# A change to a kernel

A Trainium2 kernel in raw Bass. Each change is traced through the code before it is run; then its result is given, and at the end why.

## The kernel

This version passes the check below. Parts that the changes do not touch are left out, as marked.

~~~python
from contextlib import ExitStack
import concourse.bass as bass
from concourse import mybir
F32 = mybir.dt.float32
BF16 = mybir.dt.bfloat16
I32 = mybir.dt.int32
F16 = mybir.dt.float16
ALU = mybir.AluOpType
ACT = mybir.ActivationFunctionType
AX = mybir.AxisListType.X
P = 128
N = 3125
D = 256
NT = -(-N // P)
NP = NT * P
TAIL_ROWS = N - (NT - 1) * P
GT = 5
NG = NT // GT
# ... lines 19 to 55 left out
        self.eng, self.sem, self.base, self.n, self.start = eng, sem, 0, 0, 0
    def inc(self, ins):
        ins.then_inc(self.sem, 1)
        self.n += 1
    def wait(self):
        if not (isinstance(self.base, int) and self.base + self.n == 0):
            self.eng.wait_ge(self.sem, self.base + self.n)
    def seq(self, ins):
        self.inc(ins)
        self.wait()
# ... lines 66 to 72 left out
def loop(eng, trips, body, first=0):
    body(first)
    if trips > first + 1:
        with eng.Fori(first + 1, trips) as i:
            body(i)
def zero(i):
    return isinstance(i, int) and i == 0
def row(tile, t):
    return tile[:, bass.ds(t, 1), :].rearrange("p a d -> p (a d)")
def table_rows(tab):
    return tab.rearrange("(t p) f -> p t f", p=P)
def kernel_body(nc, x, src, dst, edge_weight, g0_w1, g0_w2, g0_gamma, g0_beta, f0_wgat,
# ... lines 85 to 93 left out
        ctx = ExitStack()
# ... lines 95 to 101 left out
        def sb(name, shape, dt=F32):
            return ctx.enter_context(nc.sbuf_tensor(name + tag, shape, dt))
        def ps(name, shape, dt=F32):
            return ctx.enter_context(nc.psum_tensor(name + tag, shape, dt))
        def sem(name):
            own_sems.append(nc.alloc_semaphore(name=name + tag))
            return own_sems[-1]
        return ctx, sb, ps, sem
    def keep_sb(ctx, name, shape, dt=F32):
        return ctx.enter_context(nc.sbuf_tensor(name, shape, dt))
# ... lines 112 to 121 left out
    with top:
        weights_in, blank = top.enter_context(nc.semaphore("weights_in")), top.enter_context(nc.semaphore("blank"))
        X = keep_sb(top, "X", [P, NT, D])
        ident = keep_sb(top, "ident", [P, P])
# ... lines 126 to 130 left out
        eps_col = keep_sb(top, "eps_col", [P, 1])
        xn_tab = dram("xn_tab", [NP, D])
# ... lines 133 to 141 left out
        kv_tab = dram("kv_tab", [NP, 2 * D])
# ... lines 143 to 150 left out
                    def _(pool):
                        nc.gpsimd.iota(ii[:, :], pattern=[[1, P]], base=0, channel_multiplier=0).then_inc(iotas, 1)
                        nc.gpsimd.iota(ip[:, :], pattern=[[0, 1]], base=0, channel_multiplier=1).then_inc(iotas, 1)
# ... lines 154 to 164 left out
        def items_phase(srcI, dlI, wI, tile_row, key_rows, nbrU, dlN, tile_u, goal_rows, zeros, XN, xn_table):
            ctx, sb, ps, sem = phase()
            with ctx:
                W = 3
# ... lines 169 to 174 left out
                passed, tp = sb("passed", [P, 4, NT - 1]), sb("tp", [P, 4])
# ... lines 176 to 190 left out
                st, mv = sb("st", [P, NT, 6]), sb("mv", [P, NT, 2])
                sd, rs = sb("sd", [P, NT]), sb("rs", [P, NT])
                x_in = [sem(f"x_in{g}") for g in range(NG)]
                row_st, stats, rooted, inverse, normed, stored = (sem(n) for n in ("row_st", "stats", "rooted", "inverse", "normed", "stored"))
# ... lines 195 to 201 left out
                with nc.Block() as block:
# ... lines 203 to 212 left out
                        def root(g):
                            act.wait_ge(stats, (g + 1) * GT)
                            a.activation(sd[:, group(g)], mv[:, group(g), 1], ACT.Sqrt, bias=eps_col[:, :]).then_inc(rooted, 1)
# ... lines 216 to 250 left out
                        def statistics(g):
                            dve.wait_ge(x_in[g], 16 * (1 + (g == NG - 1)))
                            for t in range(g * GT, (g + 1) * GT):
                                v.bn_stats(st[:, t, :], X[:, t, :]).then_inc(row_st, 1)
                            for t in range(g * GT, (g + 1) * GT):
                                dve.wait_ge(row_st, t + 1)
                                v.bn_aggr(mv[:, t, :], st[:, t, :]).then_inc(stats, 1)
                        def norm(g):
                            dve.wait_ge(rooted, g + 1)
                            v.reciprocal(rs[:, group(g)], sd[:, group(g)]).then_inc(inverse, 1)
                            dve.wait_ge(inverse, g + 1)
                            for t in range(g * GT, (g + 1) * GT):
                                v.tensor_scalar(XN[:, t, :], X[:, t, :], mv[:, t, 0:1], rs[:, t:t + 1], ALU.subtract, ALU.mult).then_inc(normed, 1)
# ... lines 264 to 354 left out
                    def _(pe):
                        pe.wait_ge(below_t, 1)
                        nc.tensor.matmul(psS[:, NT:2 * NT - 1], odds[:, :], under_t[:, :], start=True, stop=True)
                        nc.tensor.matmul(psS[:, 0:NT - 1], ones[:, :], under_t[:, :], start=True, stop=True).then_inc(summed, 1)
# ... lines 359 to 379 left out
                        ins.then_inc(units, 1)
                        pe.wait_ge(goals, 1)
# ... lines 382 to 538 stand in the diff
            c.seq(v.tensor_scalar(pen[:, :], keep[:, :], 1.0, BIG, ALU.subtract, ALU.mult))
            c.seq(v.tensor_tensor(tmp[:, 0:1], dstf[:, NJ - 1:NJ], nextf[:, :], ALU.is_equal))
            c.seq(v.scalar_tensor_tensor(cont[:, :], dstf[:, NJ - 1:NJ], 1.0, tmp[:, 0:1], ALU.add, ALU.mult))
            c.seq(v.tensor_scalar(cont[:, :], cont[:, :], 1.0, None, ALU.subtract))
        def sort_start_phase(key_dram, pay_dram, key, lo, hi, carried):
            E, T, J, W = E2, NJ2, J2, 2
            payloads = [pay_dram]
            outer, osb, _, osem = phase()
            with outer:
                B = -(-T // P)
                TB = T // B
# ... lines 550 to 553 left out
                def load_block():
                    ctx, sb, ps, sem = phase()
                    with ctx:
                        raw = [sb(f"raw{n}", [P, B, P], I32) for n in range(W)]
                        rawf = [sb(f"rawf{n}", [P, B, P]) for n in range(W)]
                        psT = ps("psT", [P, 2, 512])
                        halves, r_in, floats, turned, copied, k_out = (sem(n) for n in ("halves", "r_in", "floats", "turned", "copied", "k_out"))
                        row16, nil16, lowi = sb("row16", [P, 2, B, P], F16), sb("nil16", [MORE, P], F16), sb("lowi", [P, B, P], I32)
                        n_in, drained = [0], sem("drained")
                        with nc.Block() as block:
# ... lines 564 to 577 left out
                            def _(dve):
# ... lines 579 to 581 left out
                                for n, dr in enumerate([key_dram] + payloads):
                                    i0 = raw[n][0:TB, :, :] if dr.dtype == I32 else raw[n][:, :, :].bitcast(F32)[0:TB, :, :]
# ... lines 584 to 624 left out
        def gnn0_phase(srcI, dlI, wI, tile_row, key_rows, XN, tile_u, goal_rows, H, gam, bet,
                       keyC, lo, hi, carried, first, endrow, none_row, firstrow, pay_out):
            ctx, sb, ps, sem = phase()
            with ctx:
# ... lines 629 to 636 left out
                T = NJ2
# ... lines 638 to 646 left out
                hot_row, hot_col = sb("hot_row", [P, 2, JS, P], F16), sb("hot_col", [P, 2, JS, T], F16)
                junk1, junk2 = sb("junk1", [P, JS, 2, NH]), sb("junk2", [P, JS, P], BF16)
                psP, psH, psL = ps("psP", [P, 512]), ps("psH", [P, 512]), ps("psL", [P, 512])
# ... lines 650 to 663 left out
                spot = sb("spot", [P, 2, GI], I32)
# ... lines 665 to 1025 left out
            hot_row, hot_col = sb("hot_row", [P, NT, P], BF16), sb("hot_col", [P, NT, T], BF16)
# ... lines 1027 to 1035 left out
            def _(pool):
                nc.gpsimd.iota(iota_i[:, :], pattern=[[1, T]], base=0, channel_multiplier=0).then_inc(iotas, 1)
# ... lines 1038 to 1097 left out
                st, mv = sb("st", [P, NT, 6]), sb("mv", [P, NT, 2])
                sd, rs = sb("sd", [P, NT]), sb("rs", [P, NT])
                xn, wp = sb("xn", [P, 2, GT, D]), sb("wp", [P, 2, PN])
# ... lines 1101 to 1103 left out
                chain, added, turned, columns, mm1, ev1, counted = (sem(n) for n in ("chain", "added", "turned", "columns", "mm1", "ev1", "counted"))
                col_var, col_sd, scaled, tanhs, mm2, resid = (sem(n) for n in ("col_var", "col_sd", "scaled", "tanhs", "mm2", "resid"))
                row_st, stats, rooted, inverse, normed, x_turned, laid, projected, evacuated, wp_in = (
                    sem(n) for n in ("row_st", "stats", "rooted", "inverse", "normed", "x_turned", "laid", "projected", "evacuated", "wp_in"))
# ... lines 1108 to 1173 left out
                        def evacuate(g):
                            for t in tiles(g):
                                dve.wait_ge(projected, t + 1)
                                v.tensor_copy(sink[:, t, 0:PN], ps1[:, t % 2, 0:PN]).then_inc(evacuated, 1)
# ... lines 1178 to 1253 left out
                        def lay_sums(g):
                            if g >= 2:
                                act.wait_ge(mm1, 2 * (g - 1))
                            for t in tiles(g):
                                act.wait_ge(turned, t + 1)
                                a.copy(NXT[:, g % 2, :, t % GT * P:(t % GT + 1) * P], psT[:, t % 2, 0:D].rearrange("p (k c) -> p k c", k=2)).then_inc(columns, 1)
# ... lines 1260 to 1269 left out
                        def root(g):
                            act.wait_ge(stats, (g + 1) * GT)
                            a.activation(sd[:, group(g)], mv[:, group(g), 1], ACT.Sqrt, bias=eps_col[:, :]).then_inc(rooted, 1)
                        def lay_rows(g):
                            for t in tiles(g):
                                act.wait_ge(x_turned, t + 1)
                                a.copy(XNT[:, g, :, t % GT * P:(t % GT + 1) * P], psT[:, t % 2, 0:D].rearrange("p (k c) -> p k c", k=2)).then_inc(laid, 1)
# ... lines 1277 to 1295 left out
        E0, FF0 = f0_w1.shape[0], f0_w1.shape[2]
# ... lines 1297 to 1332 left out
                hT, Ye = sb("hT", [P, 2, FC0, GT * P]), sb("Ye", [P, 2, GT, D])
# ... lines 1334 to 1694 left out
        def add_experts_phase(G, table, w_dram, bias, kv, Qs):
            ctx, sb, ps, sem = phase()
            with ctx:
                PN, KN = 3 * D, 2 * D
                Y = sb("Y", [P, 2, E0, GT, D])
                b2s, gS, gT = sb("b2s", [E0, D]), sb("gS", [P, NT, E0]), sb("gT", [E0, NT, P])
                shift = sb("shift", [P, 3, GT, D])
                st, mv = sb("st", [P, NT, 6]), sb("mv", [P, NT, 2])
                sd, rs = sb("sd", [P, NT]), sb("rs", [P, NT])
                xn, xt = sb("xn", [P, 2, GT, D]), sb("xt", [P, 2, 2, GT * P])
                wp, bb, pr = sb("wp", [P, 2, PN]), sb("bb", [P, PN]), sb("pr", [P, 2, GT, KN])
                psT, psP, psA = ps("psT", [P, 2, 512]), ps("psP", [P, 2, 1024]), ps("psA", [P, 2, 512])
                y_in = [sem("y_in0"), sem("y_in1")]
                stored, kv_stored = [sem("stored0"), sem("stored1")], [sem("kv_stored0"), sem("kv_stored1")]
                b2_in, w_in, gates, gates_t, gates_s, biased, shifted, weighed, summed, row_st, stats = (
                    sem(n) for n in ("b2_in", "w_in", "gates", "gates_t", "gates_s", "biased", "shifted", "weighed", "summed", "row_st", "stats"))
                rooted, inverse, normed, turned, columns, projected, evacuated = (
                    sem(n) for n in ("rooted", "inverse", "normed", "turned", "columns", "projected", "evacuated"))
# ... lines 1713 to 1716 left out
                with nc.Block() as block:
# ... lines 1718 to 1840 left out
                    def _(act):
# ... lines 1842 to 1847 left out
                        def root(g):
                            act.wait_ge(stats, (g + 1) * GT)
                            a.activation(sd[:, group(g)], mv[:, group(g), 1], ACT.Sqrt, bias=eps_col[:, :]).then_inc(rooted, 1)
                        def lay_rows(g):
                            for t in tiles(g):
                                act.wait_ge(turned, t + 1)
                                if g >= 2:
                                    act.wait_ge(projected, t - 2 * GT + 1)
                                a.copy(xt[:, g % 2, :, t % GT * P:(t % GT + 1) * P], psT[:, t % 2, 0:D].rearrange("p (k c) -> p k c", k=2)).then_inc(columns, 1)
# ... lines 1857 to 1870 left out
        def gate_phase(SC, E, G, chosen=None, weight=None):
            ctx, sb, ps, sem = phase()
            with ctx:
# ... lines 1874 to 1876 left out
                arg, exped, chain = sem("arg"), sem("exped"), sem("chain")
# ... lines 1878 to 1905 left out
                    def _(act):
                        act.wait_ge(arg, 1)
                        a.activation(e2[:, :], e2[:, :], ACT.Exp).then_inc(exped, 1)
        E3, FF3 = f1_w1.shape[0], f1_w1.shape[2]
        FC3 = FF3 // P
        MAX_BLOCKS = (2 * N + E3 * (P - 1)) // P
# ... lines 1912 to 1918 stand in the diff
            with ctx:
                both, tot, cum, S = (sb(n, [P, E, NT]) for n in ("both", "tot", "cum", "S"))
                psI, psTot, psV = ps("psI", [P, 512]), ps("psTot", [P, 512]), ps("psV", [P, 512])
                valid, pad_row, k128 = sb("valid", [P, 1]), sb("pad_row", [P, 2]), sb("k128", [P, NT])
                cnt, blocks, last, off = (sb(n, [P, E]) for n in ("cnt", "blocks", "last", "off"))
# ... lines 1924 to 1932 stand in the diff
                b1r, psB = sb("b1r", [E * FC3, P]), ps("psB", [P, 512])
                b1_in, b1_turned, b1_out = sem("b1_in"), sem("b1_turned"), sem("b1_out")
                with nc.Block() as block:
                    @block.sync
                    def _(sp):
                        sp.dma_start(b1r[:, :], f1_b1.rearrange("e (c p) -> (e c) p", p=P)).then_inc(b1_in, 16)
                    @block.scalar
                    def _(act):
                        act.wait_ge(b1_turned, 1)
                        a.copy(b1T[:, :], psB[:, 0:E * FC3]).then_inc(b1_out, 1)
                    @block.tensor
                    def _(pe):
                        pe.wait_ge(marked, 1)
                        nc.tensor.matmul(psTot[:, 0:E * NT], ones[:, :], flat(both[:, :, :]), start=True, stop=True)
                        nc.tensor.matmul(psI[:, 0:E * NT], upper[:, :], flat(both[:, :, :]), start=True, stop=True).then_inc(summed, 1)
                        pe.wait_ge(b1_in, 16)
                        nc.tensor.transpose(psB[:, 0:E * FC3], b1r[:, :], ident[0:E * FC3, 0:E * FC3]).then_inc(b1_turned, 1)
# ... lines 1950 to 1956 left out
                    def _(dve):
# ... lines 1958 to 2006 left out
                        c.seq(v.tensor_scalar(block_expert[:, :], bf[:, :], float(E - 1), None, ALU.min))
                        dve.wait_ge(joined, NG)
                        c.seq(v.tensor_copy(named[:, :], psV[:, 0:KB]))
                        c.inc(v.tensor_scalar(second[:, :], named[:, :], float(NP), -float(NP), ALU.is_gt, ALU.mult))
                        c.seq(v.scalar_tensor_tensor(stray[:, :], named[:, :], 0.5, own_row[:, :], ALU.is_lt, ALU.mult))
# ... lines 2012 to 2027 stand in the diff
                def after(eng, sem_, value):
                    if not isinstance(value, int) or value > 0:
# ... lines 2030 to 2032 left out
                with nc.Block() as block:
                    @block.gpsimd
                    def _(pool):
                        def gather(k):
                            pool.indirect_dma_start(out=xb[:, k % S, :], out_offset=None, in_=xn_tab,
                                                    in_offset=bass.IndirectOffsetOnAxis(ap=token_of[:, k:k + 1], axis=0)).then_inc(x_in[k % S], 16)
                        for k in range(S):
                            gather(k)
                        for k in range(KB):
                            if k + S < KB:
                                pool.wait_ge(turned, k + 1)
                                gather(k + S)
                            pool.wait_ge(rows_read, k + 1)
                            pool.indirect_dma_start(out=y_tab, out_offset=bass.IndirectOffsetOnAxis(ap=place_of[:, k:k + 1], axis=0),
                                                    in_=yb[:, k % S, :], in_offset=None).then_inc(y_out[k % S], 16)
# ... lines 2048 to 2050 left out
                    def _(sp):
                        sp.dma_start(bet[:, :], f1_beta.partition_broadcast(P)).then_inc(beta_in, 16)
                        sp.dma_start(b2s[:, :, :].rearrange("p e d -> p (e d)"), f1_b2.rearrange("e d -> (e d)").partition_broadcast(P)).then_inc(b2_in, 16)
                    @block.tensor
                    def _(pe):
                        def turn(k, s, i):
# ... lines 2057 to 2081 left out
                        def body(i):
# ... lines 2083 to 2101 left out
                        def body(i):
                            for s in range(S):
                                if there(S * i + s + 1):
                                    relu(S * i + s + 1, (s + 1) % S)
# ... lines 2106 to 2144 left out
                st, mv, sd, rs = sb("st", [P, NT, 6]), sb("mv", [P, NT, 2]), sb("sd", [P, NT]), sb("rs", [P, NT])
# ... lines 2146 to 2219 left out
        def attention_phase(nbrU, dlN, tile_u, Qs, acc):
# ... lines 2221 to 2223 left out
            QU = 4
# ... lines 2225 to 2228 left out
            with ctx:
# ... lines 2230 to 2232 left out
                S, ex = sb("S", [P, 2, GI, H]), sb("ex", [P, 2, GI, H])
                pen, gate = sb("pen", [P, 2, PW]), sb("gate", [1, 2, 2, H, GI + 1])
                F, R, M, A, E = (sb(n, [P, P]) for n in ("F", "R", "M", "A", "E"))
# ... lines 2236 to 2253 left out
                with nc.Block() as block:
# ... lines 2255 to 2296 left out
                        def products(b, k):
                            s, u, q = k // HP, k % HP * QU, RING * b + k
                            hold(dve, kv_in[k], 16 * QU * (b + 1))
                            hold(dve, expanded, q + 1)
                            v.tensor_tensor(KV[:, s, u:u + QU, 0:D], KV[:, s, u:u + QU, 0:D], psQ[:, k % 2, :].rearrange("p (x d) -> p x d", d=D),
                                            ALU.mult).then_inc(q_read, 1)
# ... lines 2303 to 2477 left out
                        def body(b):
                            for k in range(RING):
                                step(b, k)
# ... lines 2481 to 2484 left out
                    def _(act):
# ... lines 2486 to 2523 left out
                        def sums(b, k):
# ... lines 2525 to 2529 left out
                            a.copy(msg[:, k % 2, :, :, DH], ex[:, s, u:u + QU, :]).then_inc(dens, 1)
# ... lines 2531 to 2548 left out
                        def body(b):
                            for k in range(RING):
                                step(b, k)
# ... lines 2552 to 2627 stand in the diff
                pen2 = keep_sb(f_ctx, "pen2", [P, NJ2])
                cont2 = keep_sb(f_ctx, "cont2", [P, 1])
                end2 = keep_sb(f_ctx, "end2", [P, NT], I32)
                first2 = keep_sb(f_ctx, "first2", [P, NT], I32)
                h_ctx = ExitStack()
                with h_ctx:
# ... lines 2634 to 2648 left out
                    XNT0 = keep_sb(r_ctx, "XNT0", [P, NG, 2, GT * P])
                    b1T0 = keep_sb(r_ctx, "b1T0", [P, E0 * FC0])
# ... lines 2651 to 2666 stand in the diff
                token_of = keep_sb(w_ctx, "token_of", [P, MAX_BLOCKS], I32)
                place_of = keep_sb(w_ctx, "place_of", [P, MAX_BLOCKS], I32)
                b1T1 = keep_sb(w_ctx, "b1T1", [P, E3 * FC3])
                W1r = keep_sb(w_ctx, "W1r", [P, 2, E3, FF3])
                W2r = keep_sb(w_ctx, "W2r", [P, FC3, E3, D])
                r_ctx = ExitStack()
# ... lines 2673 to 2682 stand in the diff
        'L0_ffn_W1', 'L0_ffn_b1', 'L0_ffn_W2', 'L0_ffn_b2', 'L0_ffn_edge_index', 'L1_gnn_W_qkv', 'L1_gnn_b_qkv',
        'L1_gnn_W_out', 'L1_gnn_b_out', 'L1_ffn_gate_w', 'L1_ffn_gate_b', 'L1_ffn_w1', 'L1_ffn_b1', 'L1_ffn_w2',
        'L1_ffn_b2', 'L1_ffn_gamma', 'L1_ffn_beta']
def kernel(**inputs):
# ... lines 2687 to 2692 left out
    for name in _INS:
        arr = _np.ascontiguousarray(inputs[name])
        arrays[f"in_{name}_dram"] = arr
        args.append(nc.dram_tensor(f"in_{name}_dram", arr.shape, _mybir.dt.from_np(arr.dtype), kind="ExternalInput").ap())
# ... lines 2697 to 2700 left out
~~~

## The check

Each version is built for the chip and then run in the instruction-level simulator with its race detector on. The run must end, and the outputs must be finite and agree with the reference within bounds. A version can fail by a data race, a semaphore race, a deadlock, NaN or inf, wrong values, a read of memory that it has not written, or a refusal by the build. The simulator fills memory that was never written with NaN and refuses most reads of bytes that still belong to an earlier tile.

## Change 1, to the kernel above

~~~diff
--- before.py
+++ after.py
@@ -382,157 +382,6 @@
                         for b in range(4):
                             ins = nc.tensor.transpose(psU[0:IU, b * P:(b + 1) * P], goal[:, b * IU:(b + 1) * IU], ident[:, :])
                         ins.then_inc(goals_t, 1)
-        def norm_phase(table=None, rows_keep=None, cols_keep=None, project=None, q_keep=None, fetch=None):
-            ctx, sb, ps, sem = phase()
-            with ctx:
-                turn = cols_keep is not None or project is not None
-                st, mv = sb("st", [P, NT, 6]), sb("mv", [P, NT, 2])
-                sd, rs = sb("sd", [P, NT]), sb("rs", [P, NT])
-                xn = rows_keep if rows_keep is not None else sb("xn", [P, 2 * GT, D])
-                stats, rooted, chain, normed = (sem(n) for n in ("stats", "rooted", "chain", "normed"))
-                stored = [sem("stored0"), sem("stored1")]
-                row_at = lambda t: t if rows_keep is not None else t % (2 * GT)
-                if turn:
-                    turned, columns = sem("turned"), sem("columns")
-                    psT = ps("psT", [P, 2, 512])
-                    xt = cols_keep if cols_keep is not None else sb("xt", [P, 2, 2, GT * P])
-                    group_at = lambda g: g if cols_keep is not None else g % 2
-                to_tables = False
-                if project:
-                    w_dram, PN, bias, sink = project
-                    w_in, projected, evacuated = sem("w_in"), sem("projected"), sem("evacuated")
-                    p_stored = [sem("p_stored0"), sem("p_stored1")]
-                    wp = sb("wp", [P, 2, PN])
-                    psP = ps("psP", [P, 2, 512 * -(-PN // 512)])
-                    bb = sb("bb", [P, PN])
-                    to_tables = isinstance(sink, list)
-                    if to_tables:
-                        Q0 = D if q_keep is not None else 0
-                        pr = sb("pr", [P, 2 * GT, PN - Q0])
-                    cuts = [(0, PN, 0)] if PN <= 512 else [(0, 256, 0), (256, PN, 512)]
-                    n_w = 16 * (1 + (bias is not None))
-                tiles = lambda g: range(g * GT, (g + 1) * GT)
-                with nc.Block() as block:
-                    @block.sync
-                    def _(sp):
-                        if project:
-                            sp.dma_start(wp[:, :, :], w_dram.rearrange("(k p) n -> p k n", p=P)).then_inc(w_in, 16)
-                            if bias is not None:
-                                sp.dma_start(bb[:, :], bias.partition_broadcast(P)).then_inc(w_in, 16)
-                        def store_projected(g):
-                            sp.wait_ge(evacuated, (g + 1) * GT)
-                            for tab, a0, w in sink:
-                                sp.dma_start(table_rows(tab)[:, g * GT:(g + 1) * GT, :], pr[:, g % 2 * GT:(g % 2 + 1) * GT, a0:a0 + w]).then_inc(p_stored[g % 2], 16)
-                        for g in range(NG):
-                            if table is not None:
-                                a0 = row_at(g * GT)
-                                sp.wait_ge(normed, (g + 1) * GT)
-                                sp.dma_start(table_rows(table)[:, g * GT:(g + 1) * GT, :], xn[:, a0:a0 + GT, :]).then_inc(stored[g % 2], 16)
-                            if to_tables and g:
-                                store_projected(g - 1)
-                        if to_tables:
-                            store_projected(NG - 1)
-                            for s in range(2):
-                                sp.wait_ge(p_stored[s], 16 * len(sink) * ((NG + 1 - s) // 2))
-                        if table is not None:
-                            for s in range(2):
-                                sp.wait_ge(stored[s], 16 * ((NG + 1 - s) // 2))
-                    @block.vector
-                    def _(dve):
-                        c = Count(dve, chain)
-                        def statistics(g):
-                            for t in tiles(g):
-                                c.inc(v.bn_stats(st[:, t, :], X[:, t, :]))
-                            c.wait()
-                            for t in tiles(g):
-                                ins = v.bn_aggr(mv[:, t, :], st[:, t, :])
-                            ins.then_inc(stats, 1)
-                        def evacuate(g):
-                            for t in tiles(g):
-                                dve.wait_ge(projected, t + 1)
-                                if to_tables and g >= 2 and t == g * GT:
-                                    dve.wait_ge(p_stored[g % 2], 16 * len(sink) * (g // 2))
-                                for a0, a1, spot in cuts:
-                                    if to_tables and a0 < Q0:
-                                        o = q_keep[:, t, :]
-                                    else:
-                                        o = pr[:, t % (2 * GT), a0 - Q0:a1 - Q0] if to_tables else sink[:, t, a0:a1]
-                                    i0 = psP[:, t % 2, spot:spot + a1 - a0]
-                                    ins = v.tensor_tensor(o, i0, bb[:, a0:a1], ALU.add) if bias is not None else v.tensor_copy(o, i0)
-                                ins.then_inc(evacuated, 1)
-                        statistics(0)
-                        for g in range(NG):
-                            if g + 1 < NG:
-                                statistics(g + 1)
-                            dve.wait_ge(rooted, g + 1)
-                            c.seq(v.reciprocal(rs[:, g * GT:(g + 1) * GT], sd[:, g * GT:(g + 1) * GT]))
-                            if rows_keep is None and g >= 2:
-                                if turn:
-                                    dve.wait_ge(turned, (g - 1) * GT)
-                                if table is not None:
-                                    dve.wait_ge(stored[g % 2], 16 * (g // 2))
-                            for t in tiles(g):
-                                v.tensor_scalar(xn[:, row_at(t), :], X[:, t, :], mv[:, t, 0:1], rs[:, t:t + 1], ALU.subtract, ALU.mult).then_inc(normed, 1)
-                            if project and g:
-                                if g == 1:
-                                    dve.wait_ge(w_in, n_w)
-                                evacuate(g - 1)
-                        if project:
-                            evacuate(NG - 1)
-                    @block.scalar
-                    def _(act):
-                        pieces = []
-                        if fetch is not None:
-                            Wu, Wd = fetch
-                            half = E3 // 2
-                            pieces = [(Wu[:, c, h * half:(h + 1) * half, :], f1_w1[h * half:(h + 1) * half, c * P:(c + 1) * P, :].rearrange("e p f -> p e f"))
-                                      for h in range(2) for c in range(2)]
-                            pieces += [(Wd[:, f, :, :], f1_w2[:, f * P:(f + 1) * P, :].rearrange("e p d -> p e d")) for f in range(FC3)]
-                        def root(g):
-                            act.wait_ge(stats, g + 1)
-                            a.activation(sd[:, g * GT:(g + 1) * GT], mv[:, g * GT:(g + 1) * GT, 1], ACT.Sqrt, bias=eps_col[:, :]).then_inc(rooted, 1)
-                        def lay(g):
-                            for t in tiles(g):
-                                act.wait_ge(turned, t + 1)
-                                if cols_keep is None and g >= 2:
-                                    act.wait_ge(projected, t - 2 * GT + 1)
-                                a.copy(xt[:, group_at(g), :, t % GT * P:(t % GT + 1) * P], psT[:, t % 2, 0:D].rearrange("p (k c) -> p k c", k=2)).then_inc(columns, 1)
-                        root(0)
-                        for g in range(NG):
-                            if g + 1 < NG:
-                                root(g + 1)
-                            if turn:
-                                lay(g)
-                            for tile, dr in pieces[2 * g:2 * g + 2]:
-                                act.dma_start(tile, dr).then_inc(weights_in, 16)
-                    @block.tensor
-                    def _(pe):
-                        def turn_rows(g):
-                            for t in tiles(g):
-                                pe.wait_ge(normed, t + 1)
-                                if t >= 2:
-                                    pe.wait_ge(columns, t - 1)
-                                nc.tensor.transpose(psT[:, t % 2, 0:P], xn[:, row_at(t), 0:P], ident[:, :])
-                                nc.tensor.transpose(psT[:, t % 2, P:D], xn[:, row_at(t), P:D], ident[:, :]).then_inc(turned, 1)
-                        def products(g):
-                            for t in tiles(g):
-                                pe.wait_ge(columns, t + 1)
-                                if t >= 2:
-                                    pe.wait_ge(evacuated, t - 1)
-                                for a0, a1, spot in cuts:
-                                    for k in range(2):
-                                        ins = nc.tensor.matmul(psP[:, t % 2, spot:spot + a1 - a0], xt[:, group_at(g), k, t % GT * P:(t % GT + 1) * P],
-                                                               wp[:, k, a0:a1], start=(k == 0), stop=(k == 1))
-                                ins.then_inc(projected, 1)
-                        if turn:
-                            turn_rows(0)
-                            if project:
-                                pe.wait_ge(w_in, n_w)
-                            for g in range(NG):
-                                if g + 1 < NG:
-                                    turn_rows(g + 1)
-                                if project:
-                                    products(g)
         def run_flags(dve, c, dstf, nextf, NJ, keep, pen, cont, tmp):
             c.seq(v.memset(keep[:, 0:1], 0.0))
             c.seq(v.tensor_tensor(keep[:, 1:NJ], dstf[:, 1:NJ], dstf[:, 0:NJ - 1], ALU.is_equal))
@@ -1912,7 +1761,7 @@
         SLOTS = 4
         assert MAX_BLOCKS % SLOTS == 0
         y_tab = dram("y_tab", [2 * NP + MAX_BLOCKS * P, D])
-        def dispatch_phase(chosen, token_of, place_of, block_expert, b1T):
+        def dispatch_phase(chosen, token_of, place_of, block_expert, b1T, room):
             E, KB = E3, MAX_BLOCKS
             HB = 2 * GT
             ctx, sb, ps, sem = phase()
@@ -1924,9 +1773,15 @@
                 pf, pos, pick = sb("pf", [P, 2, NT]), sb("pos", [P, 2, NT], I32), sb("pick", [P, NT, E])
                 parti, part = sb("parti", [P, 2, 2, NT], I32), sb("part", [P, 2, 2, NT])
                 name = sb("name", [P, 2, NT])
-                hot_row, hot_col = sb("hot_row", [P, 2, HB, P]), sb("hot_col", [P, 2, HB, KB])
+                cut, space = [0], room[:, :, :].rearrange("p t f -> p (t f)")
+                def within(n):
+                    cut[0] += n
+                    return space[:, cut[0] - n:cut[0]]
+                hot_row = within(2 * HB * P).rearrange("p (s u e) -> p s u e", s=2, e=P)
+                hot_col = within(2 * HB * KB).rearrange("p (s u k) -> p s u k", s=2, k=KB)
+                passed = within(KB * E).rearrange("p (k e) -> p k e", e=E)
                 second, named, own_row, stray = sb("second", [P, KB]), sb("named", [P, KB]), sb("own_row", [P, KB]), sb("stray", [P, KB])
-                passed, bf = sb("passed", [P, KB, E]), sb("bf", [P, KB])
+                bf = sb("bf", [P, KB])
                 chain, marked, summed, hots, joined = (sem(n) for n in ("chain", "marked", "summed", "hots", "joined"))
                 flat = lambda t: t.rearrange("p e t -> p (e t)")
                 over_t = lambda t: t.unsqueeze(2).broadcast_to([P, E, NT])
@@ -2012,16 +1867,21 @@
                         c.inc(v.scalar_tensor_tensor(second[:, :], named[:, :], -1.0, second[:, :], ALU.add, ALU.add))
                         c.seq(v.scalar_tensor_tensor(place_of[:, :], named[:, :], -1.0, stray[:, :], ALU.add, ALU.add))
                         c.seq(v.tensor_scalar(token_of[:, :], second[:, :], 0.0, None, ALU.max))
-        def sparse_experts_phase(block_expert, token_of, place_of, W1r, W2r, b1T):
+        def sparse_experts_phase(block_expert, token_of, place_of, W1r, W2r, b1T, room):
             KB, S = MAX_BLOCKS, SLOTS
             PASSES = KB // S
             ctx, sb, ps, sem = phase()
             with ctx:
-                xb, xT, w1c = sb("xb", [P, S, D]), sb("xT", [P, 2, 2, P]), sb("w1c", [P, 2, 2, FF3])
-                hT, yb = sb("hT", [P, 2, FC3, P]), sb("yb", [P, S, D])
-                b2s = sb("b2s", [P, E3, D])
+                cut, space = [0], room[:, :, :].rearrange("p t f -> p (t f)")
+                def within(n):
+                    cut[0] += n * D
+                    return space[:, cut[0] - n * D:cut[0]].rearrange("p (n d) -> p n d", d=D)
+                xb, yb, b2s = within(S), within(S), within(E3)
+                bet = space[:, cut[0]:cut[0] + D]
+                xT, w1c = sb("xT", [P, 2, 2, P]), sb("w1c", [P, 2, 2, FF3])
+                hT = sb("hT", [P, 2, FC3, P])
                 psX, psH, psY = ps("psX", [P, 2, 512]), ps("psH", [P, 2, 512]), ps("psY", [P, 2, 512])
-                bet, beta_in, b2_in, shifted = sb("bet", [P, D]), sem("beta_in"), sem("b2_in"), sem("shifted")
+                beta_in, b2_in, shifted = sem("beta_in"), sem("b2_in"), sem("shifted")
                 x_in, y_out = [sem(f"x_in{s}") for s in range(S)], [sem(f"y_out{s}") for s in range(S)]
                 turned, columns, w1_copied, hidden, acted, rows_out, rows_read = (
                     sem(n) for n in ("turned", "columns", "w1_copied", "hidden", "acted", "rows_out", "rows_read"))
@@ -2552,76 +2412,183 @@
                         loop(act, TRIPS, body)
                         for k in range(LAG):
                             step(TRIPS, k, False)
-        def out_phase(agg):
+        def finish_phase(agg, SC, W1r, W2r):
             H, DH = 8, 32
+            E = E3
             ctx, sb, ps, sem = phase()
             with ctx:
-                XNR = sb("XNR", [P, NT, D])
-                wo, bo = sb("wo", [P, 2, D]), sb("bo", [P, D])
-                u, ut = sb("u", [P, GT, D]), sb("ut", [P, 2, GT, P])
-                psT, psO = ps("psT", [P, 2, 512]), ps("psO", [P, 2, 512])
-                w_in, summed, turned, columns, done, added, chain = (sem(n) for n in ("w_in", "summed", "turned", "columns", "done", "added", "chain"))
+                store = W2r[:, :, :, :].rearrange("p f e d -> p (f e d)")
+                ring = lambda n: store[:, n * 2 * GT * D:(n + 1) * 2 * GT * D].rearrange("p (s t d) -> p s t d", s=2, d=D)
+                XNR, u, ut, xn, xt = (ring(n) for n in range(5))
+                wo, bo, wp, bb = sb("wo", [P, 2, D]), sb("bo", [P, D]), sb("wp", [P, 2, E]), sb("bb", [P, E])
+                st, mv = sb("st", [P, NT, 6]), sb("mv", [P, NT, 2])
+                sd, rs = sb("sd", [P, NT]), sb("rs", [P, NT])
+                psT, psO, psX, psP = ps("psT", [P, 2, 512]), ps("psO", [P, 3, 512]), ps("psX", [P, 2, 512]), ps("psP", [P, 512])
+                bo_in, w_in, wp_in = sem("bo_in"), sem("w_in"), sem("wp_in")
+                xr_in, stored = [sem("xr_in0"), sem("xr_in1")], [sem("stored0"), sem("stored1")]
+                shifted, summed, turned, columns, done, added, row_st, stats = (
+                    sem(n) for n in ("shifted", "summed", "turned", "columns", "done", "added", "row_st", "stats"))
+                rooted, inverse, normed, xturned, xcolumns, projected, logits = (
+                    sem(n) for n in ("rooted", "inverse", "normed", "xturned", "xcolumns", "projected", "logits"))
+                tiles = lambda g: range(g * GT, (g + 1) * GT)
+                group = lambda g: slice(g * GT, (g + 1) * GT)
                 with nc.Block() as block:
                     @block.sync
                     def _(sp):
+                        def rows(g):
+                            sp.dma_start(XNR[:, g % 2, :, :], table_rows(xn_tab)[:, group(g), :]).then_inc(xr_in[g % 2], 16)
+                        rows(0)
                         sp.dma_start(wo[:, :, :], g1_wout.rearrange("(k p) n -> p k n", p=P)).then_inc(w_in, 16)
-                        sp.dma_start(bo[:, :], g1_bout.partition_broadcast(P)).then_inc(w_in, 16)
-                        sp.dma_start(XNR[:, :, :], table_rows(xn_tab)).then_inc(w_in, 16)
+                        sp.dma_start(bo[:, :], g1_bout.partition_broadcast(P)).then_inc(bo_in, 16)
+                        rows(1)
+                        sp.dma_start(wp[:, :, :], f1_gw.rearrange("(k p) n -> p k n", p=P)).then_inc(wp_in, 16)
+                        sp.dma_start(bb[:, :], f1_gb.partition_broadcast(P)).then_inc(wp_in, 16)
+                        for g in range(2, NG):
+                            sp.wait_ge(summed, (g - 1) * GT)
+                            rows(g)
+                        for g in range(NG):
+                            sp.wait_ge(normed, (g + 1) * GT)
+                            sp.dma_start(table_rows(xn_tab)[:, group(g), :], xn[:, g % 2, :, :]).then_inc(stored[g % 2], 16)
+                        for s in range(2):
+                            sp.wait_ge(stored[s], 16 * ((NG + 1 - s) // 2))
+                    @block.gpsimd
+                    def _(pool):
+                        pool.wait_ge(bo_in, 16)
+                        for g in range(NG):
+                            nc.gpsimd.tensor_tensor(X[:, group(g), :], X[:, group(g), :], bo[:, :].unsqueeze(1).broadcast_to([P, GT, D]), ALU.add).then_inc(shifted, 1)
                     @block.vector
                     def _(dve):
-                        dve.wait_ge(w_in, 48)
-                        def body(g):
-                            if not zero(g):
-                                hold(dve, turned, g * GT)
-                            for s in range(GT):
-                                t = g * GT + s
-                                v.tensor_tensor(u[:, s, :].rearrange("p (c h) -> p c h", h=H), row(agg, t).rearrange("p (h c) -> p c h", h=H)[:, 0:DH, :],
-                                                row(XNR, t).rearrange("p (c h) -> p c h", h=H), ALU.add).then_inc(summed, 1)
-                            for s in range(GT):
-                                t = g * GT + s
-                                v.tensor_tensor(row(X, t), row(X, t), bo[:, :], ALU.add).then_inc(chain, 1)
-                            for s in range(GT):
-                                t = g * GT + s
-                                hold(dve, done, t + 1)
-                                hold(dve, chain, t + 1)
-                                v.tensor_tensor(row(X, t), row(X, t), psO[:, s % 2, 0:D], ALU.add).then_inc(added, 1)
-                        loop(dve, NG, body)
+                        def lay_sums(g):
+                            dve.wait_ge(xr_in[g % 2], 16 * (g // 2 + 1))
+                            if g >= 2:
+                                dve.wait_ge(turned, (g - 1) * GT)
+                            for t in tiles(g):
+                                v.tensor_tensor(u[:, g % 2, t % GT, :].rearrange("p (c h) -> p c h", h=H), agg[:, t, :].rearrange("p (h c) -> p c h", h=H)[:, 0:DH, :],
+                                                XNR[:, g % 2, t % GT, :].rearrange("p (c h) -> p c h", h=H), ALU.add).then_inc(summed, 1)
+                        def add_rows(g):
+                            dve.wait_ge(shifted, g + 1)
+                            for t in tiles(g):
+                                dve.wait_ge(done, t + 1)
+                                v.tensor_tensor(X[:, t, :], X[:, t, :], psO[:, t % 3, 0:D], ALU.add).then_inc(added, 1)
+                        def statistics(g):
+                            for t in tiles(g):
+                                dve.wait_ge(added, t + 1)
+                                v.bn_stats(st[:, t, :], X[:, t, :]).then_inc(row_st, 1)
+                            for t in tiles(g):
+                                dve.wait_ge(row_st, t + 1)
+                                v.bn_aggr(mv[:, t, :], st[:, t, :]).then_inc(stats, 1)
+                        def norm(g):
+                            dve.wait_ge(rooted, g + 1)
+                            v.reciprocal(rs[:, group(g)], sd[:, group(g)]).then_inc(inverse, 1)
+                            if g >= 2:
+                                dve.wait_ge(xturned, (g - 1) * GT)
+                                dve.wait_ge(stored[g % 2], 16 * (g // 2))
+                            dve.wait_ge(inverse, g + 1)
+                            for t in tiles(g):
+                                v.tensor_scalar(xn[:, g % 2, t % GT, :], X[:, t, :], mv[:, t, 0:1], rs[:, t:t + 1], ALU.subtract, ALU.mult).then_inc(normed, 1)
+                        lay_sums(0)
+                        lay_sums(1)
+                        for g in range(NG):
+                            if 1 <= g < NG - 1:
+                                lay_sums(g + 1)
+                            add_rows(g)
+                            statistics(g)
+                            if g:
+                                norm(g - 1)
+                        norm(NG - 1)
+                        dve.wait_ge(wp_in, 32)
+                        dve.wait_ge(projected, NT)
+                        v.tensor_tensor(SC[:, :, :], psP[:, 0:NT * E].rearrange("p (t e) -> p t e", e=E), bb[:, :].unsqueeze(1).broadcast_to([P, NT, E]),
+                                        ALU.add).then_inc(logits, 1)
                     @block.tensor
                     def _(pe):
-                        pe.wait_ge(w_in, 48)
-                        def body(g):
-                            for s in range(GT):
-                                hold(pe, summed, g * GT + s + 1)
-                                if not zero(g) or s >= 2:
-                                    hold(pe, columns, g * GT + max(s - 1, 0))
-                                nc.tensor.transpose(psT[:, s % 2, 0:P], u[:, s, 0:P], ident[:, :])
-                                nc.tensor.transpose(psT[:, s % 2, P:D], u[:, s, P:D], ident[:, :]).then_inc(turned, 1)
-                            for s in range(GT):
-                                hold(pe, columns, g * GT + s + 1)
-                                if not zero(g) or s >= 2:
-                                    hold(pe, added, g * GT + max(s - 1, 0))
+                        def turn_sums(g):
+                            for t in tiles(g):
+                                pe.wait_ge(summed, t + 1)
+                                if t >= 2:
+                                    pe.wait_ge(columns, t - 1)
+                                nc.tensor.transpose(psT[:, t % 2, 0:P], u[:, g % 2, t % GT, 0:P], ident[:, :])
+                                nc.tensor.transpose(psT[:, t % 2, P:D], u[:, g % 2, t % GT, P:D], ident[:, :]).then_inc(turned, 1)
+                        def attend(g):
+                            for t in tiles(g):
+                                pe.wait_ge(columns, t + 1)
+                                if t >= 3:
+                                    pe.wait_ge(added, t - 2)
                                 for k in range(2):
-                                    ins = nc.tensor.matmul(psO[:, s % 2, 0:D], ut[:, k, s, :], wo[:, k, :], start=(k == 0), stop=(k == 1))
+                                    ins = nc.tensor.matmul(psO[:, t % 3, 0:D], ut[:, g % 2, t % GT, k * P:(k + 1) * P], wo[:, k, :],
+                                                           start=(k == 0), stop=(k == 1))
                                 ins.then_inc(done, 1)
-                        loop(pe, NG, body)
+                        def turn_rows(g):
+                            for t in tiles(g):
+                                pe.wait_ge(normed, t + 1)
+                                if t >= 2:
+                                    pe.wait_ge(xcolumns, t - 1)
+                                nc.tensor.transpose(psX[:, t % 2, 0:P], xn[:, g % 2, t % GT, 0:P], ident[:, :])
+                                nc.tensor.transpose(psX[:, t % 2, P:D], xn[:, g % 2, t % GT, P:D], ident[:, :]).then_inc(xturned, 1)
+                        def project(g):
+                            for t in tiles(g):
+                                pe.wait_ge(xcolumns, t + 1)
+                                for k in range(2):
+                                    ins = nc.tensor.matmul(psP[:, t * E:(t + 1) * E], xt[:, g % 2, t % GT, k * P:(k + 1) * P], wp[:, k, :], start=(k == 0), stop=(k == 1))
+                                ins.then_inc(projected, 1)
+                        turn_sums(0)
+                        pe.wait_ge(w_in, 16)
+                        attend(0)
+                        turn_sums(1)
+                        attend(1)
+                        pe.wait_ge(wp_in, 32)
+                        for g in range(NG):
+                            if g + 2 < NG:
+                                turn_sums(g + 2)
+                            turn_rows(g)
+                            if g + 2 < NG:
+                                attend(g + 2)
+                            project(g)
                     @block.scalar
                     def _(act):
-                        def body(g):
-                            for s in range(GT):
-                                hold(act, turned, g * GT + s + 1)
-                                if not zero(g):
-                                    hold(act, done, g * GT)
-                                a.copy(ut[:, :, s, :], psT[:, s % 2, 0:D].rearrange("p (k c) -> p k c", k=2)).then_inc(columns, 1)
-                        loop(act, NG, body)
+                        half = E // 2
+                        pieces = [(W1r[:, c, h * half:(h + 1) * half, :], f1_w1[h * half:(h + 1) * half, c * P:(c + 1) * P, :].rearrange("e p f -> p e f"))
+                                  for h in range(2) for c in range(2)]
+                        def lay_sums(g):
+                            for t in tiles(g):
+                                act.wait_ge(turned, t + 1)
+                                if g >= 2:
+                                    act.wait_ge(done, t - 2 * GT + 1)
+                                a.copy(ut[:, g % 2, t % GT, :], psT[:, t % 2, 0:D]).then_inc(columns, 1)
+                        def lay_rows(g):
+                            for t in tiles(g):
+                                act.wait_ge(xturned, t + 1)
+                                if g >= 2:
+                                    act.wait_ge(projected, t - 2 * GT + 1)
+                                a.copy(xt[:, g % 2, t % GT, :], psX[:, t % 2, 0:D]).then_inc(xcolumns, 1)
+                        def root(g):
+                            act.wait_ge(stats, (g + 1) * GT)
+                            a.activation(sd[:, group(g)], mv[:, group(g), 1], ACT.Sqrt, bias=eps_col[:, :]).then_inc(rooted, 1)
+                        lay_sums(0)
+                        lay_sums(1)
+                        root(0)
+                        for g in range(NG):
+                            for tile, dr in pieces[g:g + 1]:
+                                act.dma_start(tile, dr).then_inc(weights_in, 16)
+                            if g + 2 < NG:
+                                lay_sums(g + 2)
+                            lay_rows(g)
+                            if g + 1 < NG:
+                                root(g + 1)
+                        act.wait_ge(projected, NT)
+                        for s in range(2):
+                            act.wait_ge(stored[s], 16 * ((NG + 1 - s) // 2))
+                        for f in range(FC3):
+                            act.dma_start(W2r[:, f, :, :], f1_w2[:, f * P:(f + 1) * P, :].rearrange("e p d -> p e d")).then_inc(weights_in, 16)
         start_phase()
         i_ctx = ExitStack()
         with i_ctx:
             nbrU = keep_sb(i_ctx, "nbrU", [P, NU], I32)
             dlN = keep_sb(i_ctx, "dlN", [P, NU + UP])
             tile_u = keep_sb(i_ctx, "tile_u", [P, NU + UP], I32)
+            G0 = keep_sb(i_ctx, "G0", [P, E0, NT])
             f_ctx = ExitStack()
             with f_ctx:
-                G0 = keep_sb(f_ctx, "G0", [P, E0, NT])
                 src2 = keep_sb(f_ctx, "src2", [P, NJ2], I32)
                 dst2 = keep_sb(f_ctx, "dst2", [P, NJ2], I32)
                 keep2 = keep_sb(f_ctx, "keep2", [P, NJ2])
@@ -2651,16 +2618,13 @@
                     HG = keep_sb(r_ctx, "HG", [P, NT, 24])
                     gnn0_dense(H0, gam0, bet0, firstC, dst2, keep2, pen2, cont2, src2, XNT0, f0_wgat, 16, HG[:, :, 8:24])
                     gat_phase(HG, XNT0, b1T0, cont2, end2, G0)
-                agg1 = keep_sb(f_ctx, "agg1", [P, NT, D + 8])
-                q_ctx = ExitStack()
-                with q_ctx:
-                    Qs = keep_sb(q_ctx, "Qs", [P, NT, D])
-                    add_experts_phase(G0, xn_tab, g1_wqkv, g1_bqkv, kv_tab, Qs)
-                    attention_phase(nbrU, dlN, tile_u, Qs, agg1)
-                out_phase(agg1)
-        e_ctx = ExitStack()
-        with e_ctx:
-            weight1 = keep_sb(e_ctx, "weight1", [P, 2, NT])
+            agg1 = keep_sb(i_ctx, "agg1", [P, NT, D + 8])
+            q_ctx = ExitStack()
+            with q_ctx:
+                Qs = keep_sb(q_ctx, "Qs", [P, NT, D])
+                add_experts_phase(G0, xn_tab, g1_wqkv, g1_bqkv, kv_tab, Qs)
+                attention_phase(nbrU, dlN, tile_u, Qs, agg1)
+            weight1 = keep_sb(i_ctx, "weight1", [P, 2, NT])
             w_ctx = ExitStack()
             with w_ctx:
                 block_expert = keep_sb(w_ctx, "block_expert", [P, MAX_BLOCKS], I32)
@@ -2673,10 +2637,10 @@
                 with r_ctx:
                     SC1 = keep_sb(r_ctx, "SC1", [P, NT, E3])
                     chosen = keep_sb(r_ctx, "chosen", [P, 2, NT, E3])
-                    norm_phase(table=xn_tab, project=(f1_gw, E3, f1_gb, SC1), fetch=(W1r, W2r))
+                    finish_phase(agg1, SC1, W1r, W2r)
                     gate_phase(SC1, E3, None, chosen, weight1)
-                    dispatch_phase(chosen, token_of, place_of, block_expert, b1T1)
-                sparse_experts_phase(block_expert, token_of, place_of, W1r, W2r, b1T1)
+                    dispatch_phase(chosen, token_of, place_of, block_expert, b1T1, agg1)
+                sparse_experts_phase(block_expert, token_of, place_of, W1r, W2r, b1T1, agg1)
             combine_phase(weight1)
 _INS = ['x', 'src', 'dst', 'edge_weight', 'L0_gnn_weight1', 'L0_gnn_weight2', 'L0_gnn_gamma', 'L0_gnn_beta',
         'L0_ffn_W_gat', 'L0_ffn_att_src', 'L0_ffn_att_dst', 'L0_ffn_b_gat', 'L0_ffn_ln_gamma', 'L0_ffn_ln_beta',
~~~

### Trace

1. Hunks in order.
 - `norm_phase` is removed, with its semaphores and the `pieces` fetch.
 - `dispatch_phase` gains `room`; `hot_row`, `hot_col` and `passed` become slices of it.
 - `sparse_experts_phase` gains `room`; `xb`, `yb`, `b2s` and `bet` become slices.
 - `out_phase` becomes `finish_phase(agg, SC, W1r, W2r)`: rings in `W2r`, PSUM `psT`, `psO`, `psX`, `psP`, and about 22 semaphores.
 - The driver moves `G0`, `agg1` and `weight1` to `i_ctx`, ends `f_ctx` earlier, and calls the new phase inside `w_ctx`.

2. Sizes. N=3125 gives NT=25, GT=5, NG=5. E3 and FF3 come from input shapes that are not printed. The rings need 5·2·5·256 = 12800 elements of `W2r`, that is FC3·E3 ≥ 50. The old fetch issued at most 10 pieces, so 4+FC3 ≤ 10. E3=16 with FC3=4 satisfies this (64·256 = 16384) and gives MAX_BLOCKS=64, divisible by SLOTS. These values are assumed below; they are not proved by the printed lines.

3. Does `room` hold the slices? `agg1` has 25·264 = 6600 elements. Dispatch takes 2·10·128 + 2·10·64 + 64·16 = 4864. Sparse takes 1024 + 1024 + 4096 + 256 = 6400. Both fit.

4. PSUM banks in `finish_phase`: 2 + 3 + 2 + 1 = 8, exactly the banks that the Trainium skill's PSUM page gives. `add_experts_phase` also uses 2 + 4 + 2, so no kept PSUM tensor takes one. `psP` uses 25·16 = 400 of 512 columns.

5. `psP` holds 25 groups in one bank, each with `start=True`. The PSUM page says that a start clears written bits across the bank but not data. Each group's two matmuls are adjacent on PE, so no group is open when the next starts. DVE reads only after `projected, NT`, so the bank has no concurrent reader.

6. SP and `XNR`. `rows(2)` waits `summed` ≥ 5, `rows(3)` ≥ 10, `rows(4)` ≥ 15; the slot's former group has then been read. DVE waits `xr_in[g % 2]` ≥ 16, 16, 32, 32, 48. `rows(2)` is issued after DVE consumed the first 16, so two transfers never share a semaphore in flight.

7. Can the write to `xn_tab` overtake its read? The store of group g waits `normed` ≥ 5(g+1). DVE reaches that after `lay_sums(g)` waited the full load increment, so load g landed first, and groups are disjoint rows.

8. `u` and `ut`. `lay_sums(2)` on DVE waits `turned` ≥ 5, the reads of group 0. ACT's copy of t=10 waits `done` ≥ 1, and t=24 waits 15, the matmul of t=14. `psT` at t waits `columns` ≥ t−1, covering tile t−2. `psO` at t=3 waits `added` ≥ 1, and t=24 waits 22, covering tile 21 in bank 0.

9. `xn` and `xt`. `norm(2)` waits `xturned` ≥ 5 and `stored[0]` ≥ 16; `norm(3)` waits 10 and `stored[1]` ≥ 16; `norm(4)` waits 15 and `stored[0]` ≥ 32. ACT at t=10 waits `projected` ≥ 1 before reusing `xt`. `psX` waits `xcolumns` ≥ t−1. Each reuse has both readers covered.

10. Same-engine hazards on DVE. `bn_stats` waits `added` ≥ t+1, `bn_aggr` waits `row_st`, and `tensor_scalar` waits `inverse`. `mv` is reached through `stats` → ACT → `rooted`. The Vector page warns that program order alone does not cover such reads; these waits do.

11. `X` has a new writer, GpSimd, adding `bo`. It waits `bo_in` ≥ 16; DVE's `add_rows(g)` waits `shifted` ≥ g+1 before touching group g. Operands are SBUF fp32, so no PSUM access arises there.

12. Deadlock, first trips. PE finishes `attend(0)` with `added` from DVE `add_rows(0)`. In `attend(1)`, t=9 needs `added` ≥ 7. DVE first runs `lay_sums(2)`, which needs `turned` ≥ 5 and `rows(2)`, both available. PE then runs `turn_sums(2)`; t=12 needs `columns` ≥ 11. ACT passes `root(0)` once `statistics(0)` finishes, then `lay_sums(2)`. `turn_rows(0)` needs `norm(0)`, which follows `statistics(1)`, satisfied by `attend(1)`.

13. Middle and last trips. At PE g=2, `turn_sums(4)` needs `summed` 25 from DVE trip 3; that needs `turned` ≥ 15 and `rows(4)`. `add_rows(3)` needs `attend(3)`, issued in PE trip 1. `turn_rows(2)` needs `norm(2)`, whose `rooted` ≥ 3 comes after `lay_rows(1)`. `turn_rows(3)` needs `norm(3)` after `statistics(4)`, and `attend(4)` precedes it on PE. ACT `root(4)` waits `stats` 25, then `norm(4)`, `turn_rows(4)`, `lay_rows(4)` follow. SP has passed all loads before the first store is required. No cycle.

14. `W2r` is both scratch and weight destination. ACT issues its loads after `projected` ≥ 25 and `stored` ≥ 48 and 32. `projected` follows every PE read of `ut`, `xt`, `u`, `xn`, and through `summed` every DVE read of `XNR`; `stored` covers DMA reads of `xn`. Nothing else reads the rings.

15. `weights_in` gets four `W1r` pieces at g=0..3, then FC3 pieces: still 4+FC3 increments in the old order. The waits inside the sparse phase are left out.

16. Driver lifetimes. `G0` is in `i_ctx`, so ending `f_ctx` leaves it valid for `add_experts_phase`. `attention_phase` gets only `i_ctx` tiles and `Qs`. `agg1` is read in `finish_phase`, a Block before dispatch overwrites it. Sparse reuses it after dispatch's Block; `weight1` outlives `w_ctx` for `combine_phase`.

17. Space. `X`, `agg1`, `W1r`, `W2r` come to 25600 + 26400 + 65536 + 65536 = 183072 bytes of about 212992. `finish_phase` adds about 4.3 KB; sparse about 14 KB. `nbrU` widths and several kept tiles are not printed, so the total cannot be formed. Moving over 20 KB of scratch into `agg1` offsets its longer life.

18. No fault was found. The riskiest access is the `W2r` load over live rings, closed by `act.wait_ge(projected, NT)` with the `stored` waits. Residual risk lies in unprinted shapes and total space. The forecast is a pass.

Verdict before the run: it passes the check (chance of passing: 82 in 100).

### Result

The version passed the check. It also gave the right result on a Trainium2 chip.

## Why change 1 passed

A near version failed with a data race:

~~~text
PsumBankConflict: PSUM bank conflict (core 0): DVE READ(psO_10) and the earlier PE WRITE(psO_10) both use PSUM bank 2, partitions 0-31, and nothing orders them: the earlier instruction is PE instruction #5261 and engine DVE is only synchronized with PE instructions through #5259.
Prior Instruction I-14968 :  PE Matmult out=[dt.float32@psO_10_set+256:[[1024, 128], [1, 256]]] in=[dt.float32@wo_10_set+256:[[512, 128], [1, 256]], dt.float32@W2r_set+5504:[[16384, 128], [1, 128]]] start_tensor_calc=False stop_tensor_calc=True tile_size=(128, 128) tile_position=(0, 0)  update:S[done_10]++1
[cut]
~~~

From that version to this one:

~~~diff
--- before.py
+++ after.py
@@ -2424,5 +2424,5 @@
                 st, mv = sb("st", [P, NT, 6]), sb("mv", [P, NT, 2])
                 sd, rs = sb("sd", [P, NT]), sb("rs", [P, NT])
-                psT, psO, psX, psP = ps("psT", [P, 2, 512]), ps("psO", [P, 2, 512]), ps("psX", [P, 2, 512]), ps("psP", [P, 512])
+                psT, psO, psX, psP = ps("psT", [P, 2, 512]), ps("psO", [P, 3, 512]), ps("psX", [P, 2, 512]), ps("psP", [P, 512])
                 bo_in, w_in, wp_in = sem("bo_in"), sem("w_in"), sem("wp_in")
                 xr_in, stored = [sem("xr_in0"), sem("xr_in1")], [sem("stored0"), sem("stored1")]
@@ -2470,5 +2470,5 @@
                             for t in tiles(g):
                                 dve.wait_ge(done, t + 1)
-                                v.tensor_tensor(X[:, t, :], X[:, t, :], psO[:, t // 2 % 2, t % 2 * D:(t % 2 + 1) * D], ALU.add).then_inc(added, 1)
+                                v.tensor_tensor(X[:, t, :], X[:, t, :], psO[:, t % 3, 0:D], ALU.add).then_inc(added, 1)
                         def statistics(g):
                             for t in tiles(g):
@@ -2513,8 +2513,8 @@
                             for t in tiles(g):
                                 pe.wait_ge(columns, t + 1)
-                                if t >= 4:
-                                    pe.wait_ge(added, t - 3)
+                                if t >= 3:
+                                    pe.wait_ge(added, t - 2)
                                 for k in range(2):
-                                    ins = nc.tensor.matmul(psO[:, t // 2 % 2, t % 2 * D:(t % 2 + 1) * D], ut[:, g % 2, t % GT, k * P:(k + 1) * P], wo[:, k, :],
+                                    ins = nc.tensor.matmul(psO[:, t % 3, 0:D], ut[:, g % 2, t % GT, k * P:(k + 1) * P], wo[:, k, :],
                                                            start=(k == 0), stop=(k == 1))
                                 ins.then_inc(done, 1)
~~~

The place most easily broken is `psO`. `add_rows` lets DVE read tile t as soon as `done` reaches t+1, while PE runs on to the next tiles. With `psO[:, t % 3, 0:D]`, tiles t, t+1 and t+2 lie in three different banks. PE returns to a bank only at t+3, after `pe.wait_ge(added, t - 2)`: t=3 waits for 1 and t=24 for 22, so the earlier tile in that bank has been read.

The near version put two tiles into one bank, `psO[:, t // 2 % 2, t % 2 * D:(t % 2 + 1) * D]`, with a wait on `added` only from t=4. The blamed write has offset +256, the odd half, k=1 of a tile with `t % GT` = 1, likely t=1. Each tile takes two matmuls. DVE is ordered only through #5259, likely the second matmul of the even tile, while #5261 is the second of the odd tile. Nothing separates DVE's read of one half from PE's write of the other.

The rule comes from the message and from the Trainium skill's PSUM page: two engines may not touch one bank and quadrant at once, even at disjoint columns.

The trace in hindsight. The forecast was right. Steps 4 and 8 decide it: eight banks, and "covering tile 21 in bank 0" for t=24. Step 8 covers reuse after three tiles. It does not spell out that PE's next two writes fall outside the bank being read, which is where the near version failed; step 18 ranked the `W2r` load higher.

Step 17 is false in "offsets its longer life": `agg1` takes 26400 bytes, while, under step 2's shapes, the moved scratch is 25600 bytes in the sparse phase and 19456 in dispatch.

Steps 2, 3 and 17 rest on assumed shapes. The message's `W2r` row of 16384 elements confirms FC3·E3 = 64, not its split. The pass settles the total space. Step 15 leaves the `weights_in` waits unseen.

To carry over. When a change lets PE run several tiles ahead of a reader in PSUM, check that the tile being read shares no bank and quadrant with any tile PE may still write before its wait that covers the read of that tile; disjoint columns do not suffice.
